# A change to a kernel

A Trainium2 kernel in raw Bass. Each change is traced through the code before it is run; then its result is given, and at the end why.

## The inputs

From the reference program:

~~~python
kernel_name = 'mk_xattn_ffn_d4_seqx_r8_a59b2f'
~~~

The reference program's inputs, by name, type and shape:

~~~text
x: float32 [32, 128, 128]
ctx_1024: float32 [32, 128, 128]
L0_xattn_Wg: float32 [128, 8]
L0_xattn_bg: float32 [8]
L0_xattn_W1: float32 [8, 128, 512]
L0_xattn_b1: float32 [8, 512]
L0_xattn_W2: float32 [8, 512, 128]
L0_xattn_b2: float32 [8, 128]
L0_ffn_centroids: float32 [8, 128]
L0_ffn_routing_bias: float32 [8]
L0_ffn_Wfc_r: float32 [8, 512, 128]
L0_ffn_Wproj_r: float32 [8, 128, 512]
L0_ffn_Wfc_sh: float32 [2, 512, 128]
L0_ffn_Wproj_sh: float32 [2, 128, 512]
L1_xattn_Wq: float32 [128, 128]
L1_xattn_bq: float32 [128]
L1_xattn_Wk: float32 [128, 128]
L1_xattn_bk: float32 [128]
L1_xattn_Wv: float32 [128, 128]
L1_xattn_bv: float32 [128]
L1_xattn_Wo: float32 [128, 128]
L1_xattn_bo: float32 [128]
L1_ffn_gate_w: float32 [8, 128]
L1_ffn_fc1_w: float32 [8, 512, 128]
L1_ffn_fc1_b: float32 [8, 1, 512]
L1_ffn_fc2_w: float32 [8, 512, 128]
L1_ffn_fc2_b: float32 [8, 1, 128]
L2_xattn_w_concat: float32 [128, 128]
L2_ffn_weight: float32 [128, 128]
L2_ffn_bias: float32 [128]
L3_xattn_Wq: float32 [16, 128, 8]
L3_xattn_Wk: float32 [16, 128, 8]
L3_xattn_Wv: float32 [16, 128, 8]
L3_xattn_Wo: float32 [128, 128]
L3_ffn_router_w: float32 [32, 128]
L3_ffn_router_bias: float32 [32]
L3_ffn_gate_w: float32 [32, 128, 128]
L3_ffn_up_w: float32 [32, 128, 128]
L3_ffn_down_w: float32 [32, 128, 128]
L3_ffn_sgate_w: float32 [512, 128]
L3_ffn_sup_w: float32 [512, 128]
L3_ffn_sdown_w: float32 [128, 512]
~~~

## The kernel

This version passes the check below. Parts that the changes do not touch are left out, as marked.

~~~python
from contextlib import ExitStack
import numpy as np
import concourse.bass as bass
from concourse import mybir
F32 = mybir.dt.float32
F32R = mybir.dt.float32r
BF16 = mybir.dt.bfloat16
F16 = mybir.dt.float16
FP8 = mybir.dt.float8e4
U32 = mybir.dt.uint32
I32 = mybir.dt.int32
ALU = mybir.AluOpType
ACT = mybir.ActivationFunctionType
AX = mybir.AxisListType
D = 128
TILES = 32
N = TILES * D
CH = 512
CHUNKS = N // CH
TPC = CH // D
PAIRS = CHUNKS // 2
EPS = 1e-5
EP = 40
MAXE = 36
HEADS = 16
HD = D // HEADS
PIECES = 3
GROUPS = HEADS // 4
OCT = 8
HR = D // OCT
# ... lines 31 to 36 left out
        self.sem, self.base, self.per, self.slots = sem, base, per, slots
        self.credit = per * slots
    def done(self, i):
        return i * self.per + (self.base + self.per * (1 + self.slots))
    def free(self, i):
        return i * self.per + (self.base + self.per)
class Chain:
    def __init__(self, sem):
        self.sem, self.count = sem, 0
    def __call__(self, eng, instruction):
        self.count += 1
        instruction.then_inc(self.sem, 1)
        eng.wait_ge(self.sem, self.count)
class Core:
    def __init__(self, nc, ctx):
        self.nc, self.ctx, self.counters, self.chains, self.idle = nc, ctx, {}, {}, {}
        self.passed = ctx.enter_context(nc.semaphore("s_passed"))
    def sb(self, name, shape, dt=F32, ctx=None):
        return (ctx or self.ctx).enter_context(self.nc.sbuf_tensor(name, shape, dt))
    def ps(self, name, ctx, shape=(128, CH), dt=F32):
        return ctx.enter_context(self.nc.psum_tensor(name, list(shape), dt))
    def counter(self, name, items, per=1, slots=2):
        if name not in self.counters:
            made = sum(n not in SOFTWARE for n in (*self.counters, *self.idle))
            if name not in self.idle and (name in SOFTWARE or made < SEMAPHORES):
                self.idle[name] = [self.ctx.enter_context(self.nc.semaphore(f"s_{name}")), 0]
            old = name if name in self.idle else next(n for n in self.idle if n not in SOFTWARE)
            self.counters[name] = self.idle.pop(old)
        sem, base = self.counters[name]
        self.counters[name][1] += (items + slots) * per
        return Counter(sem, base, per, slots)
# ... lines 68 to 70 left out
    def chain(self, name):
        if name not in self.chains:
            self.chains[name] = Chain(self.ctx.enter_context(self.nc.semaphore(f"s_{name}")))
        return self.chains[name]
def cols(i, n=CH):
    return bass.ds(i * n, n)
# ... lines 77 to 82 left out
def setup_phase(k, x, ctxT, router_w, router_b, logits, turned_bias):
    nc = k.nc
    with ExitStack() as here:
        stage = k.sb("ctx_stage", [128, CHUNKS, CH], F32, here)
        wr = k.sb("router_w", [D, 8], F32, here)
        br = k.sb("router_b", [128, 8], F32, here)
        bst = k.sb("first_bst", [128, TILES, 6], F32, here)
        agg = k.sb("first_agg", [128, TILES, 2], F32, here)
        std, rstd, shift = (k.sb(f"first_{w}", [128, TILES], F32, here) for w in ("std", "rstd", "shift"))
        ps = [k.ps(f"ps_logit{u}", here) for u in range(2)]
        loaded = k.counter("loaded", 2, 16, slots=0)
        arrived = [k.counter(f"arrived{c}", 1, 16, slots=0) for c in range(CHUNKS)]
        x_in = [k.counter(f"tokens_in{c}", 1, 16, slots=0) for c in range(CHUNKS)]
        high = k.counter("high", CHUNKS, slots=0)
        scored = k.counter("scored", CHUNKS, slots=0)
        kept = k.counter("kept", CHUNKS, slots=0)
        stats = k.counter("stats", CHUNKS, slots=0)
        merged = k.counter("merged", CHUNKS, slots=0)
        rooted = k.counter("rooted", CHUNKS, slots=0)
        inverted = k.counter("inverted", CHUNKS, slots=0)
        placed = k.counter("shifted", CHUNKS, slots=0)
        eps_ready = k.counter("eps_ready", 1, slots=0)
        made = k.chain("constants")
# ... lines 106 to 108 left out
        def _(sp):
            sp.dma_start(wr[:], router_w).then_inc(loaded.sem, 16)
            sp.dma_start(br[:], router_b.partition_broadcast(128)).then_inc(loaded.sem, 16)
# ... lines 112 to 118 left out
            zeros = k.xn[:].rearrange("p s n -> p (s n)").bitcast(F32)
# ... lines 120 to 127 left out
        def _(pool):
            pool.memset(k.eps[:], EPS).then_inc(eps_ready.sem, 1)
            pool.memset(k.xn[:].rearrange("p s n -> p (s n)")[:, :BLANK // 128 * DW].bitcast(F32), 0.0) \
                .then_inc(cleared.sem, 1)
            made(pool, pool.memset(k.rows[:, :, D:], 0.0))
            made(pool, pool.iota(k.slot[:], [[D, TPC]], base=0, channel_multiplier=1,
                                 allow_small_or_imprecise_dtypes=True))
            made(pool, pool.memset(k.ident[:], 0.0))
            made(pool, pool.affine_select(out=k.ident[:], in_=k.ident[:], compare_op=ALU.not_equal, fill=1.0,
                                          base=0, pattern=[[-1, D]], channel_multiplier=1))
        @block.scalar
        def _(act):
            nc.scalar.preload_act_table_set("sqrt_and_others")
            act.wait_ge(eps_ready.sem, eps_ready.done(0))
            for c in range(CHUNKS + 1):
                if c < CHUNKS:
                    part = cols(c, TPC)
                    act.wait_ge(merged.sem, merged.done(c))
                    act.activation(std[:, part], agg[:, part, 1], ACT.Sqrt, bias=k.eps[:]).then_inc(rooted.sem, 1)
                if c >= 1:
                    act.wait_ge(placed.sem, placed.done(c - 1))
                    for i in range((c - 1) * TPC, c * TPC):
                        act.activation(k.rows[:, i, :D], k.X[:, cols(i, D)], ACT.Identity, bias=shift[:, i:i + 1],
                                       scale=rstd[:, i:i + 1])
        @block.vector
        def _(dve):
            def place(c):
                part = cols(c, TPC)
                dve.wait_ge(rooted.sem, rooted.done(c))
                dve.reciprocal(rstd[:, part], std[:, part]).then_inc(inverted.sem, 1)
                dve.wait_ge(inverted.sem, inverted.done(c))
                dve.scalar_tensor_tensor(shift[:, part], agg[:, part, 0], -1.0, rstd[:, part], ALU.mult, ALU.mult) \
                    .then_inc(placed.sem, 1)
            dve.wait_ge(loaded.sem, loaded.done(1))
            for c in range(CHUNKS):
                dve.wait_ge(x_in[c].sem, x_in[c].done(0))
                for i in range(c * TPC, c * TPC + TPC):
                    done = dve.bn_stats(bst[:, i], k.X[:, cols(i, D)])
                done.then_inc(stats.sem, 1)
                dve.wait_ge(arrived[c].sem, arrived[c].done(0))
                hi, lo = (k.context[:, cols(c, TPC), part, :] for part in range(2))
                tok = stage[:, c].rearrange("p (t q) -> p t q", q=D)
                dve.tensor_copy(hi, tok).then_inc(high.sem, 1)
                dve.wait_ge(stats.sem, stats.done(c))
                for i in range(c * TPC, c * TPC + TPC):
                    done = dve.bn_aggr(agg[:, i], bst[:, i])
                done.then_inc(merged.sem, 1)
                dve.wait_ge(high.sem, high.done(c))
                dve.tensor_tensor(lo, tok, hi.bitcast(F32), ALU.subtract)
                dve.wait_ge(scored.sem, scored.done(c))
                dve.tensor_tensor(
                    logits[:, cols(c, TPC * 8)].rearrange("p (t e) -> p t e", e=8),
                    ps[c % 2][:, :TPC * 8].rearrange("p (t e) -> p t e", e=8),
                    br[:].unsqueeze(1).to_broadcast([128, TPC, 8]), ALU.add).then_inc(kept.sem, 1)
                if c >= 1:
                    place(c - 1)
            place(CHUNKS - 1)
        @block.tensor
        def _(pe):
            pe.wait_ge(loaded.sem, loaded.done(1))
            for c in range(CHUNKS):
                pe.wait_ge(arrived[c].sem, arrived[c].done(0))
                if c >= 2:
                    pe.wait_ge(kept.sem, kept.done(c - 2))
                for t in range(TPC):
                    last = pe.matmul(ps[c % 2][:, 8 * t:8 * t + 8], stage[:, c, D * t:D * t + D], wr[:],
                                     start=True, stop=True, skip_group_check=True)
# ... lines 195 to 468 stand in the diff
DW = D + PAY
BLANK = 9 * CH
BLANKS = 3
IN_ROWS = 4 * BLANK
LAST_E = 32
LAST_TILES = 96
LAST_BLANK = 8 * CH
LAST_BLANKS = 6
ROUND = 1.5 * 2.0 ** 30
CUT = 63
OUT_ROWS = TOP * N + 95 * 256
def send_rows(k, pool, rows, count, sem):
    for i in range(TILES):
        for j in range(count):
            pool.indirect_dma_start(k.in_rows[:], bass.IndirectOffsetOnAxis(ap=k.sent_to[:, j, i:i + 1], axis=0),
                                    rows[:, i], None).then_inc(sem, 16)
def route_phase(k, name, E, top, logits, rule, blocks, size=CH, bias=None, cap=None):
    nc = k.nc
    W = TILES * E
    L = TILES * (top if cap else 1)
    PARTS = N // size
    sort = E > 8
    tpb = size // D
    with ExitStack() as here:
        work = k.sb(f"{name}_work", [128, W], F32, here)
        val = k.sb(f"{name}_val", [128, W], F32, here)
        eq = k.sb(f"{name}_eq", [128, W], F32, here)
        picks = k.sb(f"{name}_picks", [128, top, W], F32, here)
        best8 = k.sb(f"{name}_best8", [128, TILES, 8], F32, here) if sort else None
        which8 = k.sb(f"{name}_which8", [128, TILES, 8], U32, here) if sort else None
        tops = k.sb(f"{name}_tops", [128, top, TILES], F32, here)
        rev = k.sb(f"{name}_rev", [128, E], F32, here)
        red = k.sb(f"{name}_red", [128, TILES], F32, here)
        before = k.sb(f"{name}_before", [128, 128], BF16, here)
# ... lines 503 to 523 left out
        ps_in = [k.ps(f"{name}_ps_in{b}", here) for b in range(banks)]
        ps_all = [k.ps(f"{name}_ps_all{b}", here) for b in range(banks)]
        ps_tab = k.ps(f"{name}_ps_tab", here)
        br = k.sb(f"{name}_br", [128, E], F32, here) if bias is not None else None
        loaded = k.counter("loaded", 1, 16) if bias is not None else None
        curves = 2 if rule == "sigmoid" else 1 if rule == "logits" else 1
        shifted = k.counter("shifted", curves)
        curved = k.counter("curved", curves)
        const = k.chain("constants")
        link = k.chain("dve_steps")
# ... lines 534 to 543 left out
        if bias is not None:
            @block.sync
            def _(sp):
                sp.nop().then_inc(loaded.sem, loaded.credit)
                sp.dma_start(br[:], bias.partition_broadcast(128)).then_inc(loaded.sem, 16)
                sp.wait_ge(loaded.sem, loaded.done(0))
        @block.gpsimd
        def _(pool):
            pool.nop().then_inc(ready.sem, ready.credit)
# ... lines 553 to 560 left out
            const(pool, pool.iota(k.rows[:, :, D:D + top], [[top * D, TILES], [1, top]], base=0,
# ... lines 562 to 570 left out
            pool.nop().then_inc(ready.sem, 1)
        @block.scalar
        def _(act):
            act.nop().then_inc(curved.sem, curved.credit)
            act.wait_ge(shifted.sem, shifted.done(0))
            if rule == "sigmoid":
                act.activation(val[:], logits[:], ACT.Sigmoid)
                act.activation(work[:], eq[:], ACT.Sigmoid).then_inc(curved.sem, 1)
                act.wait_ge(shifted.sem, shifted.done(1))
# ... lines 580 to 585 left out
        def _(pe):
            pe.nop().then_inc(counted.sem, counted.credit)
# ... lines 588 to 603 left out
        def _(dve):
            for s in (shifted, masks_ready):
                dve.nop().then_inc(s.sem, s.credit)
            if bias is not None:
                dve.wait_ge(loaded.sem, loaded.done(0))
            if rule == "sigmoid":
                dve.tensor_tensor(v3(eq[:]), v3(logits[:]),
                                              br[:].unsqueeze(1).to_broadcast([128, TILES, E]), ALU.add) \
                                                  .then_inc(shifted.sem, 1)
# ... lines 613 to 731 left out
def moe_phase(k, name, kind, E, top, blocks, w_dram, bias=None, shared=0, fixed=0):
# ... lines 733 to 746 left out
    with ExitStack() as here:
# ... lines 748 to 758 left out
        if shared:
# ... lines 760 to 766 left out
            high = k.counter("shared_high", shared, slots=0)
            low = k.counter("shared_low", shared, slots=0)
# ... lines 769 to 780 left out
        placed = k.counter("rows_placed", blocks, slots=0)
        link = k.chain("dve_steps")
        turned = k.counter("x_turned", blocks, slots=0)
        kept = k.counter("x_kept", blocks, slots=0)
# ... lines 785 to 792 left out
        def _(sp):
# ... lines 794 to 831 left out
        def _(pool):
# ... lines 833 to 844 left out
        def _(pe):
# ... lines 846 to 927 left out
        def _(act):
# ... lines 929 to 961 left out
        def _(dve):
# ... lines 963 to 997 left out
            def place(b):
                row = xr[:, b % ROWS_IN]
                mine = slice(b * TPB, b * TPB + TPB)
                dve.wait_ge(x_in[b % ROWS_IN].sem, x_in[b % ROWS_IN].done(b // ROWS_IN))
                if b > 0:
                    dve.wait_ge(placed.sem, placed.done(b - 1))
                link(dve, dve.scalar_tensor_tensor(home[:], row[:, :, D + 4], k.expert_at[:, b:b + 1], row[:, :, D],
                                                   ALU.not_equal, ALU.add))
                dve.copy_predicated(k.ids[:, mine], k.used[:, mine], home[:]).then_inc(placed.sem, 1)
# ... lines 1007 to 1025 left out
def gated_phase(k, name, E, top, w_dram, shared, choice, out):
# ... lines 1027 to 1029 left out
    HALF = TILES // 2
    NT = LAST_TILES
    NP = NT // 2
# ... lines 1033 to 1036 left out
    XIN, YOUT, GOT = 6, 4, 4 * TPC
    HROWS = HALF * top
    with ExitStack() as here:
# ... lines 1040 to 1056 left out
        got = [choice.rows[v // TPC][:, v % TPC] for v in range(GOT)]
        last_norm = choice.last
        psa = [k.ps(f"{name}_psa{u}", here, (128, 2 * CH)) for u in range(2)]
        psb = [k.ps(f"{name}_psb{u}", here, (128, 2 * CH)) for u in range(2)]
# ... lines 1061 to 1065 left out
        link = k.chain("dve_steps")
# ... lines 1067 to 1083 left out
        turned = k.counter("x_turned", 2 * NP, slots=0)
        kept = k.counter("x_kept", 2 * NP, slots=0)
# ... lines 1086 to 1090 left out
        last = k.counter("pair_second", 2 * NP, slots=0)
        ykept = k.counter("pair_rows", 2 * NP, slots=0)
        gathered = [k.counter(f"rows_back{v}", 2 * HALF * top // GOT, 32, slots=0) for v in range(GOT // 2)]
        weighed = k.counter("row_weighed", 2 * HALF * top, slots=0)
# ... lines 1095 to 1107 left out
        def _(sp):
# ... lines 1109 to 1134 left out
        def _(pool):
# ... lines 1136 to 1155 left out
        def _(pe):
# ... lines 1157 to 1193 left out
            def expert_places(n):
                _, found = nc.values_load_multi_w_load_instructions(
# ... lines 1196 to 1198 left out
            def one(p, stage):
# ... lines 1200 to 1224 left out
                else:
# ... lines 1226 to 1228 left out
                    for u, n in enumerate(tiles):
                        done = pe.matmul(psr[p % 2][:, cols(u, D)], ht[:, p % 2, cols(u, D)],
                                         wres[:, UP:][:, bass.ds(expert.pop(n), D)], start=True, stop=True,
                                         skip_group_check=True)
# ... lines 1233 to 1445 left out
    scale = float(np.float32(1.0) / np.float32(np.sqrt(np.float32(HD))))
# ... lines 1447 to 1453 left out
        ring = k.sb(f"{name}_ring", [128, 2, GROUPS, 4, 2 * D], F32R, here)
# ... lines 1455 to 1480 left out
        n_loads = (5 if stable else 1) + (3 if project else 0)
        loaded = k.counter("loaded", n_loads, 16)
# ... lines 1483 to 1499 left out
        shift = k.counter("shift", (GROUPS - stable) * TILES)
# ... lines 1501 to 1615 left out
            def split(i, u, q):
                c, n, m = chunk(i, u), i * 8 + (4 * u + q), i * 4 + (2 * u + q)
                out, ready, free = (mov, mov_ready, mov_out) if q == 0 else (flat, stat_ready, stat_out)
                pool.wait_ge(piece_out.sem, piece_out.done(n))
                pool.sem_inc(k.passed, 1)
                pool.wait_ge(free.sem, free.free(c))
                pool.sem_inc(k.passed, 1)
                pool.tensor_copy(out[:, 0], ptmp).then_inc(tmp_high.sem, 1)
                pool.wait_ge(tmp_high.sem, tmp_high.done(m))
                pool.tensor_tensor(out[:, 1], ptmp, out[:, 0].bitcast(F32), ALU.subtract).then_inc(ready.sem, 1)
# ... lines 1626 to 1790 left out
            def take(i, j):
                act.wait_ge(oturned.sem, oturned.done(batch(i, j)))
                act.wait_ge(oproj.sem, oproj.free(batch(i, j)))
                act.activation(ot[:, j % 2], psr[:, :D], ACT.Copy).then_inc(otaken.sem, 1)
# ... lines 1795 to 1888 left out
            def normalise(i, j):
                n = batch(i, j)
                dve.wait_ge(rawturned.sem, rawturned.done(n))
                o = psr[:, 2 * D:].rearrange("p (h v) -> p h v", v=HR)
                dve.wait_ge(onorm.sem, onorm.free(n))
                dve.reciprocal(rs[:, j % 2], o[:, :, HD]).then_inc(inverse.sem, 1)
                dve.wait_ge(inverse.sem, inverse.done(n))
                dve.wait_ge(oturned.sem, oturned.free(n))
                dve.tensor_tensor(ost[:, j % 2].rearrange("p (h d) -> p h d", d=HD), o[:, :, :HD],
                                            spread(rs[:, j % 2], HD), ALU.mult).then_inc(onorm.sem, 1)
# ... lines 1899 to 1929 left out
        self.shift = k.sb(f"{name}_shift", [128, 2, TPC], F32, ctx) if by_act else None
        self.placed = k.counter(f"{name}_shifted", CHUNKS, slots=0) if by_act else None
        self.bst, self.agg = small("bst", 6), small("agg", 2)
        self.root, self.log, self.var, self.fix, self.rstd = (small(w) for w in ("root", "log", "var", "fix", "rstd"))
        self.stats = k.counter(f"{name}_stats", tiles, slots=0)
        self.merged = k.counter(f"{name}_merged", tiles, slots=0)
        self.logged = k.counter(f"{name}_logged", CHUNKS, slots=0)
        self.rooted = k.counter(f"{name}_rooted", CHUNKS, slots=0)
        self.steps = 6 if by_act else 5
        self.refined = k.counter(f"{name}_refined", self.steps * CHUNKS, slots=0)
        self.normed = k.counter(f"{name}_normed", CHUNKS, slots=0)
        self.turned = k.counter(f"{name}_turned", CHUNKS, slots=0)
    def statistics(self, dve, c, first, count):
        for t in range(first, first + count):
            if c >= 2:
                dve.wait_ge(self.merged.sem, self.merged.done((c - 2) * TPC + t))
            dve.bn_stats(self.bst[:, c % 2, t], self.k.X[:, cols(c * TPC + t, D)]).then_inc(self.stats.sem, 1)
        dve.wait_ge(self.stats.sem, self.stats.done(c * TPC + first + count - 1))
        if c >= 2 and first == 0:
            dve.wait_ge(self.normed.sem, self.normed.done(c - 2))
        for t in range(first, first + count):
            dve.bn_aggr(self.agg[:, c % 2, t], self.bst[:, c % 2, t]).then_inc(self.merged.sem, 1)
# ... lines 1952 to 1984 left out
    def scale(self, act, c):
        u = c % 2
        act.wait_ge(self.placed.sem, self.placed.done(c))
        if c >= 1:
            act.wait_ge(self.turned.sem, self.turned.done(c - 1))
        for t in range(TPC):
            last = act.activation(self.xhat[:, t], self.k.X[:, cols(c * TPC + t, D)], ACT.Identity,
                                  bias=self.shift[:, u, t:t + 1], scale=self.rstd[:, u, t:t + 1])
        last.then_inc(self.normed.sem, 1)
# ... lines 1994 to 2001 left out
        self.bst, self.agg, self.root, self.log = earlier.bst, earlier.agg, earlier.root, earlier.log
        self.var, self.fix, self.rstd = earlier.var, earlier.fix, earlier.rstd
        self.shift = shift
        self.steps = 6
        self.placed = k.counter("nd_shifted", CHUNKS, slots=0)
        self.stats = k.counter("nd_stats", TILES, slots=0)
        self.merged = k.counter("nd_merged", TILES, slots=0)
        self.logged = k.counter("nd_logged", CHUNKS, slots=0)
        self.rooted = k.counter("nd_rooted", CHUNKS, slots=0)
        self.refined = k.counter("nd_refined", self.steps * CHUNKS, slots=0)
        self.normed = k.counter("nd_normed", CHUNKS, slots=0)
        self.turned = k.counter("nd_turned", CHUNKS, slots=0)
    def statistics(self, dve, c, first, count):
        if c == 0 and first == 0:
            dve.wait_ge(self.earlier.merged.sem, self.earlier.merged.done(TILES - 1))
            dve.wait_ge(self.earlier.normed.sem, self.earlier.normed.done(CHUNKS - 1))
        ChunkNorm.statistics(self, dve, c, first, count)
# ... lines 2019 to 2022 left out
    def scale(self, act, c):
        u = c % 2
        act.wait_ge(self.placed.sem, self.placed.done(c))
        if c >= 4:
            act.wait_ge(self.sent[c % 4].sem, self.sent[c % 4].done(TPC * TOP - 1))
            act.wait_ge(self.turned.sem, self.turned.done(c - 4))
        for t in range(TPC):
            last = act.activation(self.places[c % 4][:, t], self.k.X[:, cols(c * TPC + t, D)], ACT.Identity,
                                  bias=self.shift[:, u, t:t + 1], scale=self.rstd[:, u, t:t + 1])
        last.then_inc(self.normed.sem, 1)
# ... lines 2033 to 2044 left out
    def take(self, words):
        self.at += words
        return self.area[:, self.at - words:self.at]
# ... lines 2048 to 2050 left out
        E = LAST_E
        self.k, self.E = k, E
        kept = Kept(k.kept)
        k.got = kept.take(2 * TPC * 2 * D).rearrange("p (s t d) -> p s t d", s=2, t=TPC)
# ... lines 2055 to 2058 left out
        self.rows = [wide[:, :CH].rearrange("p (t d) -> p t d", d=D), wide[:, CH:].rearrange("p (t d) -> p t d", d=D),
                     k.xh4, flat.rearrange("p (t d) -> p t d", d=D)]
        self.small = kept.take(D)
        self.wr, self.br, self.rev = (kept.take(E) for _ in range(3))
# ... lines 2063 to 2071 left out
        self.shift = kept.take(2 * TPC).rearrange("p (u t) -> p u t", t=TPC)
# ... lines 2073 to 2075 left out
        self.scored = self.small
# ... lines 2077 to 2087 left out
        self.link = k.chain("dve_steps")
        self.sent = [k.counter(f"y_out{v}", 2 * TPC * TOP, 16, slots=0) for v in range(4)]
        self.last = LastNorm(k, self.shift, self.rows, self.sent, earlier)
        self.router_in = k.counter("router_in", 2, 16, slots=0)
        self.ready = k.counter("choice_ready", 1, slots=0)
        self.columns = k.counter("columns_kept", CHUNKS, slots=0)
        self.routed = k.counter("logits", CHUNKS, slots=0)
        self.logits_kept = k.counter("logits_kept", CHUNKS, slots=0)
        self.shifted = k.counter("shifted", CHUNKS, slots=0)
# ... lines 2097 to 2099 left out
        self.placed = k.counter("rows_placed", CHUNKS, slots=0)
# ... lines 2101 to 2107 left out
        made, E = self.k.chain("constants"), self.E
# ... lines 2109 to 2116 left out
        k, last = self.k, self.last
# ... lines 2118 to 2127 left out
        E = self.E
# ... lines 2129 to 2155 left out
        k, E, link, last, by_tile, every_tile = self.k, self.E, self.link, self.last, self.by_tile, self.every_tile
# ... lines 2157 to 2219 left out
        for first, shift, slots in ((0, 44, (3, 4)), (2, 46, (2, 3))):
# ... lines 2221 to 2242 left out
    scale = float(np.float32(1.0) / np.float32(np.sqrt(np.float32(HD))))
# ... lines 2244 to 2246 left out
    SLOTS = 3
# ... lines 2248 to 2254 left out
        ring = k.sb(f"{name}_ring", [128, SLOTS, GROUPS, 4, 2 * D], F32R, here)
        k.kept = k.sb("kept", [128, Choice.WORDS], F32, here)
# ... lines 2257 to 2267 left out
        got = k.got
        x8 = choice.small.bitcast(FP8)
        x16, o16 = k.xo16[:, 0], k.xo16[:, 1]
        wq = k.sb(f"{name}_wq", [D, D], F16, here)
        bq = k.sb(f"{name}_bq", [128, D], F32, here)
# ... lines 2273 to 2275 left out
        wf, step = k.scratch[:, :D], k.scratch[:, D:2 * D]
# ... lines 2277 to 2288 left out
        before = ChunkNorm(k, "na", None, xh4, kept=choice.norm_area)
        middle = ChunkNorm(k, "nb", here, xh5, by_act=True)
        after = ChunkNorm(k, "nc", here, xh6)
        loaded = k.counter("loaded", 7, 16, slots=0)
        brought = [k.counter(f"brought{u}", PAIRS, 16, slots=0) for u in range(2)]
# ... lines 2294 to 2303 left out
        wquant = k.counter("wquant", 1, slots=0)
# ... lines 2305 to 2314 left out
        rounded = k.counter("rounded", CHUNKS, slots=0)
# ... lines 2316 to 2340 left out
        link = k.chain("dve_steps")
        choice.begin_counting(before)
        last = choice.last
# ... lines 2344 to 2488 left out
            def add_returned(c, first):
                m = 2 * (c - 2) + first // 2
                if first == 0:
                    pool.wait_ge(brought[c % 2].sem, brought[c % 2].done(c // 2))
                for j in range(2):
                    for t in range(first, first + 2):
                        i = c * TPC + t
                        row = got[:, c % 2, t, cols(j, D)]
                        last = pool.tensor_scalar(row, row, k.gates[:, j, i:i + 1], None, ALU.mult)
                last.then_inc(weighed_rows.sem, 1)
                pool.wait_ge(weighed_rows.sem, weighed_rows.done(m))
                x = k.X[:, cols(2 * c + first // 2, 2 * D)].rearrange("p (t d) -> p t d", d=D)
                for j in range(2):
                    pool.tensor_tensor(x, x, got[:, c % 2, first:first + 2, cols(j, D)], ALU.add) \
                        .then_inc(added_rows.sem, 1)
                    if j == 0:
                        pool.wait_ge(added_rows.sem, added_rows.done(2 * m))
# ... lines 2506 to 2790 left out
            def take(n):
                act.wait_ge(oturned.sem, oturned.done(n))
                if n >= 2:
                    act.wait_ge(oproj.sem, oproj.done(n - 2))
                act.activation(ot[:, n % 2], psr[:, :D], ACT.Copy).then_inc(otaken.sem, 1)
# ... lines 2796 to 2874 left out
            def normalise(n):
                dve.wait_ge(rawturned.sem, rawturned.done(n))
                o = psr[:, 2 * D:].rearrange("p (h v) -> p h v", v=HR)
                if n >= 2:
                    dve.wait_ge(onorm.sem, onorm.done(n - 2))
                dve.reciprocal(rs[:, n % 2], o[:, :, HD]).then_inc(inverse.sem, 1)
                dve.wait_ge(inverse.sem, inverse.done(n))
                if n >= 2:
                    dve.wait_ge(oturned.sem, oturned.done(n - 2))
                dve.tensor_tensor(ost[:, n % 2].rearrange("p (h d) -> p h d", d=HD), o[:, :, :HD],
                                  spread(rs[:, n % 2], HD), ALU.mult).then_inc(onorm.sem, 1)
# ... lines 2886 to 2981 left out
        k.X = k.sb("X", [128, N])
        k.rows = k.sb("Y", [128, TILES, DW])
        k.Y = k.rows[:].rearrange("p t w -> p (t w)")[:, :N]
        with ExitStack() as same:
            k.columns = k.sb("columns", [128, 2, N], F32, same)
        k.xn = k.sb("xn", [128, 2, N], F32R)
        k.ident = k.sb("ident", [D, D])
        k.sent_to = k.sb("sent_to", [128, TOP, TILES], U32)
        k.gates = k.sb("gates", [128, TOP, TILES])
# ... lines 2991 to 2995 left out
        k.eps = k.sb("eps", [128, 1])
# ... lines 2997 to 3094 left out
    got = np.asarray(result.results[0]["out_x"])
    return np.ascontiguousarray(got.reshape(D, TILES, D).transpose(1, 0, 2))
~~~

## The check

Each version is built for the chip and then run in the instruction-level simulator with its race detector on. The run must end, and the outputs must be finite and agree with the reference within bounds. A version can fail by a data race, a semaphore race, a deadlock, NaN or inf, wrong values, a read of memory that it has not written, or a refusal by the build. The simulator fills memory that was never written with NaN and refuses most reads of bytes that still belong to an earlier tile. The race detector takes semaphore waits and drains, with what follows from them, as order. Queue order serves between TensorE's matmuls and transposes, except in the row-tile case below; on another engine it does not order a compute instruction's write after an earlier compute instruction's read, whatever the distance. It also counts as data races, when nothing orders them, two engines on one PSUM bank and 32-partition quadrant, reads included; two matmuls from different row tiles of one tiling mode into one bank and quadrant; and two Pool instructions in which different Q7 cores both read or both write the same 16 partitions, the cores being counted from each operand's start partition. A wait on an engine's compute instruction covers its earlier compute instructions. Most reads of SBUF or PSUM bytes last written under another tensor's name are refused, padding included.

## Change 1, to the kernel above

~~~diff
--- before.py
+++ after.py
@@ -195,274 +195,169 @@
                 last.then_inc(scored.sem, 1)
 def returned_rows(k, c, count):
     return k.out_rows[c * CH * count:(c + 1) * CH * count].rearrange("(t p j) d -> p t (j d)", p=D, j=count)
-def add_rows(k, dve, got, brought, weighed, c, count):
-    for m in range(TPC * count):
-        j, t = divmod(m, TPC)
-        n, i = c * TPC * count + m, c * TPC + t
-        if m == 0:
-            dve.wait_ge(brought.sem, brought.done(c // 2))
-        if j > 0:
-            dve.wait_ge(weighed.sem, weighed.done(n - TPC))
-        dve.scalar_tensor_tensor(k.X[:, cols(i, D)], got[:, t, cols(j, D)], k.gates[:, j, i:i + 1],
-                                 k.X[:, cols(i, D)], ALU.mult, ALU.add).then_inc(weighed.sem, 1)
-def norm_phase(k, name, add_y=False, routed=0, add_xn=False, router=None, quant=None, rows=False, columns=True):
+def norm_phase(k, name, routed=0, add_xn=False, router=None, rows=False, columns=True):
     nc = k.nc
-    turns = bool(columns or router or quant)
+    SLOTS = 4
     with ExitStack() as here:
-        ystage = k.sb(f"{name}_ystage", [128, 2, CH], F32, here) if add_y else None
-        got = k.sb(f"{name}_got", [128, 2, TPC, routed * D], F32, here) if routed else None
-        bst = k.sb(f"{name}_bst", [128, 2, TPC, 6], F32, here)
-        agg = k.sb(f"{name}_agg", [128, 2, TPC, 2], F32, here)
-        mv = k.sb(f"{name}_mv", [128, TILES * 2], F32, here)
-        var = k.sb(f"{name}_var", [128, TILES], F32, here)
-        std = k.sb(f"{name}_std", [128, TILES], F32, here)
-        rstd = k.sb(f"{name}_rstd", [128, TILES], F32, here)
+        got = k.sb(f"{name}_got", [128, SLOTS, TPC, routed * D], F32, here) if routed else None
+        bst = k.sb(f"{name}_bst", [128, TILES, 6], F32, here)
+        agg = k.sb(f"{name}_agg", [128, TILES, 2], F32, here)
+        std, rstd, shift = (k.sb(f"{name}_{w}", [128, TILES], F32, here) for w in ("std", "rstd", "shift"))
         ring = None if rows else k.sb(f"{name}_xn", [128, 4, TPC, D], F32, here)
-        xs = k.sb(f"{name}_xs", [128, 2, CH], F32, here)
-        psa = [k.ps(f"{name}_psa{u}", here) for u in range(2)]
+        xs = k.sb(f"{name}_xs", [128, 2, CH], F32, here) if router else None
         psb = [k.ps(f"{name}_psb{u}", here) for u in range(2)]
         psl = [k.ps(f"{name}_psl{u}", here) for u in range(2)]
-        staged = k.counter("staged", CHUNKS * add_y)
-        returned = k.counter("returned", CHUNKS * add_y)
-        added = k.counter("added", CHUNKS * add_y)
-        brought = [k.counter(f"brought{u}", PAIRS, 16) if routed else None for u in range(2)]
-        weighed = k.counter("row_weighed", TILES * routed)
-        stats = k.counter("stats", CHUNKS)
-        merged = k.counter("merged", CHUNKS)
-        kept_mv = k.counter("kept_mv", CHUNKS)
-        var_eps = k.counter("var_eps", 1)
-        rooted = k.counter("rooted", 1)
-        inverted = k.counter("inverted", 1)
-        normed = k.counter("normed", CHUNKS, slots=4)
-        turned = k.counter("turned", CHUNKS * turns, slots=4)
-        taken = k.counter("taken", CHUNKS * turns)
-        high = k.counter("high", CHUNKS * bool(columns or quant))
-        low = k.counter("low", CHUNKS * bool(columns or quant))
-        scored = k.counter("scored", CHUNKS * bool(router or quant))
-        kept = k.counter("kept", CHUNKS * bool(router or quant))
-        rounded = k.counter("rounded", CHUNKS * bool(quant))
-        xn_added = k.counter("xn_added", CHUNKS, slots=4) if add_xn else None
-        wquant = k.counter("wquant", int(bool(quant)))
-        link = k.chain("dve_steps")
+        brought = [k.counter(f"brought{u}", CHUNKS // SLOTS, 16, slots=0) if routed else None for u in range(SLOTS)]
+        weighed = k.counter("row_weighed", TILES * routed, slots=0)
+        stats = k.counter("stats", CHUNKS, slots=0)
+        merged = k.counter("merged", CHUNKS, slots=0)
+        rooted = k.counter("rooted", CHUNKS, slots=0)
+        inverted = k.counter("inverted", CHUNKS, slots=0)
+        placed = k.counter("shifted", CHUNKS, slots=0)
+        normed = k.counter("normed", CHUNKS, slots=0)
+        turned = k.counter("turned", CHUNKS, slots=0)
+        taken = k.counter("taken", CHUNKS * bool(router), slots=0)
+        high = k.counter("high", CHUNKS * columns, slots=0)
+        low = k.counter("low", CHUNKS * columns, slots=0)
+        scored = k.counter("scored", CHUNKS * bool(router), slots=0)
+        kept = k.counter("kept", CHUNKS * bool(router), slots=0)
         n_loads = 0
         if router:
             wr_dram, br_dram, E, logits = router
             wr = k.sb(f"{name}_wr", [D, E], F32, here)
-            br = k.sb(f"{name}_br", [128, E], F32, here)
-            n_loads = 1 if br_dram is None else 2
-        if quant:
-            w_dram, b_dram = quant
-            n_loads = 2
-            wf = k.sb(f"{name}_wf", [D, D], F32, here)
-            step = k.sb(f"{name}_step", [D, D], F32, here)
-            wq = k.sb(f"{name}_wq", [D, D], F16, here)
-            bq = k.sb(f"{name}_bq", [D, 1], F32, here)
-            x8 = k.sb(f"{name}_x8", [128, 2, CH], FP8, here)
-            x16 = k.sb(f"{name}_x16", [128, 2, CH], F16, here)
-            o16 = k.sb(f"{name}_o16", [128, 2, CH], F16, here)
-        loaded = k.counter("loaded", n_loads, 16) if n_loads else None
+            n_loads = 1
+        loaded = k.counter("loaded", n_loads, 16, slots=0) if n_loads else None
         block = here.enter_context(nc.Block())
-        def normal(u, t, c):
+        def normal(c, t):
             if rows:
                 return k.rows[:, c * TPC + t, :D]
-            return ring[:, u, t]
+            return ring[:, c % 4, t]
         if n_loads or routed:
             @block.sync
             def _(sp):
-                if n_loads:
-                    sp.nop().then_inc(loaded.sem, loaded.credit)
                 if router:
                     sp.dma_start(wr[:], wr_dram).then_inc(loaded.sem, 16)
-                    if br_dram is not None:
-                        sp.dma_start(br[:], br_dram.partition_broadcast(128)).then_inc(loaded.sem, 16)
-                if quant:
-                    sp.dma_start(wf[:], w_dram).then_inc(loaded.sem, 16)
-                    sp.dma_start(bq[:], b_dram).then_inc(loaded.sem, 16)
                 if routed:
-                    for u in range(2):
-                        sp.nop().then_inc(brought[u].sem, brought[u].credit)
                     for c in range(CHUNKS):
-                        if c >= 2:
-                            sp.wait_ge(weighed.sem, weighed.done((c - 1) * TPC * routed - 1))
-                        sp.dma_start(got[:, c % 2], returned_rows(k, c, routed)).then_inc(brought[c % 2].sem, 16)
+                        if c >= SLOTS:
+                            sp.wait_ge(weighed.sem, weighed.done((c - SLOTS + 1) * TPC * routed - 1))
+                        sp.dma_start(got[:, c % SLOTS], returned_rows(k, c, routed)).then_inc(brought[c % SLOTS].sem, 16)
                 if n_loads:
                     sp.wait_ge(loaded.sem, loaded.done(n_loads - 1))
         @block.scalar
         def _(act):
-            for s in (staged, rooted, taken, rounded) + (() if quant else (high,)):
-                act.nop().then_inc(s.sem, s.credit)
             nc.scalar.preload_act_table_set("sqrt_and_others")
-            if add_y:
-                with act.Fori(0, PAIRS) as it:
-                    for u in range(2):
-                        c = it * 2 + u
-                        act.wait_ge(returned.sem, returned.free(c))
-                        act.sem_inc(k.passed, 1)
-                        act.activation(ystage[:, u], k.Y[:, cols(c)], ACT.Copy).then_inc(staged.sem, 1)
-            act.wait_ge(var_eps.sem, var_eps.done(0))
-            act.activation(std[:], var[:], ACT.Sqrt).then_inc(rooted.sem, 1)
-            if not turns:
-                return
-            with act.Fori(0, PAIRS) as it:
-                for u in range(2):
-                    c = it * 2 + u
-                    act.wait_ge(turned.sem, turned.done(c))
-                    if columns or quant:
-                        act.wait_ge(low.sem, low.free(c))
-                    if router:
-                        act.wait_ge(scored.sem, scored.free(c))
-                    act.activation(xs[:, u], psb[u][:], ACT.Copy).then_inc(taken.sem, 1)
-                    if columns and not quant:
-                        act.sem_inc(k.passed, 1)
-                        act.activation(k.xn[:, 0, cols(c)], psb[u][:], ACT.Copy).then_inc(high.sem, 1)
-                if quant:
-                    for u in range(2):
-                        c = it * 2 + u
-                        act.wait_ge(scored.sem, scored.done(c))
-                        act.wait_ge(kept.sem, kept.free(c))
-                        act.activation(o16[:, u], psl[u][:], ACT.Copy).then_inc(rounded.sem, 1)
+            def root(c):
+                part = cols(c, TPC)
+                act.wait_ge(merged.sem, merged.done(c))
+                act.activation(std[:, part], agg[:, part, 1], ACT.Sqrt, bias=k.eps[:]).then_inc(rooted.sem, 1)
+            def scale(c):
+                act.wait_ge(placed.sem, placed.done(c))
+                if c >= 4 and not rows:
+                    act.wait_ge(turned.sem, turned.done(c - 4))
+                for t in range(TPC):
+                    i = c * TPC + t
+                    done = act.activation(normal(c, t), k.X[:, cols(i, D)], ACT.Identity, bias=shift[:, i:i + 1],
+                                          scale=rstd[:, i:i + 1])
+                done.then_inc(normed.sem, 1)
+            def take(c):
+                act.wait_ge(turned.sem, turned.done(c))
+                if router:
+                    if c >= 2:
+                        act.wait_ge(scored.sem, scored.done(c - 2))
+                        if columns:
+                            act.wait_ge(low.sem, low.done(c - 2))
+                    act.activation(xs[:, c % 2], psb[c % 2][:], ACT.Copy).then_inc(taken.sem, 1)
+                if columns:
+                    act.activation(k.xn[:, 0, cols(c)], psb[c % 2][:], ACT.Copy).then_inc(high.sem, 1)
+            for c in range(CHUNKS + 1):
+                if c < CHUNKS:
+                    root(c)
+                if c >= 1:
+                    scale(c - 1)
+                    take(c - 1)
         @block.tensor
         def _(pe):
-            for s in (returned, turned, scored):
-                pe.nop().then_inc(s.sem, s.credit)
-            if turns:
-                if add_y:
-                    with pe.Fori(0, PAIRS) as it:
-                        for u in range(2):
-                            c = it * 2 + u
-                            pe.wait_ge(staged.sem, staged.done(c))
-                            pe.wait_ge(added.sem, added.free(c))
-                            for t in range(TPC):
-                                last = pe.transpose(psa[u][:, D * t:D * t + D], ystage[:, u, D * t:D * t + D], k.ident[:])
-                            last.then_inc(returned.sem, 1)
-                if n_loads:
-                    pe.wait_ge(loaded.sem, loaded.done(n_loads - 1))
-                if quant:
-                    pe.wait_ge(wquant.sem, wquant.done(0))
-                for i2 in range(PAIRS // 2):
-                    for w in range(2):
-                        for u in range(2):
-                            c = i2 * 4 + (2 * w + u)
-                            free = high if columns and not quant else taken
-                            pe.wait_ge(normed.sem, normed.done(c))
-                            pe.wait_ge(free.sem, free.free(c))
-                            for t in range(TPC):
-                                last = pe.transpose(psb[u][:, D * t:D * t + D], normal(2 * w + u, t, c), k.ident[:])
-                            last.then_inc(turned.sem, 1)
-                        for u in range(2):
-                            c = i2 * 4 + (2 * w + u)
-                            if router:
-                                pe.wait_ge(taken.sem, taken.done(c))
-                                pe.wait_ge(kept.sem, kept.free(c))
-                                for t in range(TPC):
-                                    last = pe.matmul(psl[u][:, E * t:E * t + E], xs[:, u, D * t:D * t + D], wr[:],
-                                                     start=True, stop=True, skip_group_check=True)
-                                last.then_inc(scored.sem, 1)
-                            if quant:
-                                pe.wait_ge(low.sem, low.done(c))
-                                pe.wait_ge(rounded.sem, rounded.free(c))
-                                pe.matmul(psl[u][:], wq[:], x16[:, u], start=True, stop=True).then_inc(scored.sem, 1)
+            if n_loads:
+                pe.wait_ge(loaded.sem, loaded.done(n_loads - 1))
+            for c in range(CHUNKS):
+                pe.wait_ge(normed.sem, normed.done(c))
+                if c >= 2 and router:
+                    pe.wait_ge(taken.sem, taken.done(c - 2))
+                if c >= 2 and columns:
+                    pe.wait_ge(high.sem, high.done(c - 2))
+                    if not router:
+                        pe.wait_ge(low.sem, low.done(c - 2))
+                for t in range(TPC):
+                    last = pe.transpose(psb[c % 2][:, D * t:D * t + D], normal(c, t), k.ident[:])
+                last.then_inc(turned.sem, 1)
+                if router:
+                    pe.wait_ge(taken.sem, taken.done(c))
+                    if c >= 2:
+                        pe.wait_ge(kept.sem, kept.done(c - 2))
+                    for t in range(TPC):
+                        last = pe.matmul(psl[c % 2][:, E * t:E * t + E], xs[:, c % 2, D * t:D * t + D], wr[:],
+                                         start=True, stop=True, skip_group_check=True)
+                    last.then_inc(scored.sem, 1)
         if add_xn:
             @block.gpsimd
             def _(pool):
-                pool.nop().then_inc(xn_added.sem, xn_added.credit)
                 for c in range(CHUNKS):
                     pool.wait_ge(normed.sem, normed.done(c))
                     here_x = k.X[:, cols(c)].rearrange("p (t d) -> p t d", d=D)
-                    pool.tensor_tensor(here_x, here_x, k.rows[:, c * TPC:c * TPC + TPC, :D], ALU.add) \
-                        .then_inc(xn_added.sem, 1)
-                pool.wait_ge(xn_added.sem, xn_added.done(CHUNKS - 1))
+                    pool.tensor_tensor(here_x, here_x, k.rows[:, c * TPC:c * TPC + TPC, :D], ALU.add)
         @block.vector
         def _(dve):
-            for s in (added, weighed, stats, merged, kept_mv, var_eps, inverted, normed, low, kept, wquant) + \
-                    ((high,) if quant else ()):
-                dve.nop().then_inc(s.sem, s.credit)
-            if n_loads:
-                dve.wait_ge(loaded.sem, loaded.done(n_loads - 1))
-            if quant:
-                link(dve, dve.tensor_scalar(wf[:], wf[:], 448.0, -448.0, ALU.min, ALU.max))
-                link(dve, dve.tensor_scalar(step[:].bitcast(U32), wf[:].bitcast(U32), 0x7F800000, None,
-                                            ALU.bitwise_and))
-                link(dve, dve.tensor_scalar(step[:], step[:], 2.0 ** -6, 1.5 * 2.0 ** 20, ALU.max, ALU.mult))
-                link(dve, dve.tensor_tensor(wf[:], wf[:], step[:], ALU.add))
-                dve.tensor_tensor(wq[:], wf[:], step[:], ALU.subtract).then_inc(wquant.sem, 1)
-            for it in range(PAIRS):
-                chunks = [(u, it * 2 + u) for u in range(2)]
-                if add_y:
-                    for u, c in chunks:
-                        dve.wait_ge(returned.sem, returned.done(c))
-                        dve.tensor_tensor(k.X[:, cols(c)], k.X[:, cols(c)], psa[u][:], ALU.add).then_inc(added.sem, 1)
-                for u, c in chunks:
-                    add_rows(k, dve, got[:, u] if routed else None, brought[u], weighed, c, routed)
-                for u, c in chunks:
-                    if add_y:
-                        dve.wait_ge(added.sem, added.done(c))
-                    if routed:
-                        dve.wait_ge(weighed.sem, weighed.done((c + 1) * TPC * routed - 1))
-                    dve.wait_ge(merged.sem, merged.free(c))
-                    for t in range(TPC):
-                        last = dve.bn_stats(bst[:, u, t], k.X[:, bass.ds(c * CH + D * t, D)])
-                    last.then_inc(stats.sem, 1)
-                for u, c in chunks:
-                    dve.wait_ge(stats.sem, stats.done(c))
-                    dve.wait_ge(kept_mv.sem, kept_mv.free(c))
-                    for t in range(TPC):
-                        last = dve.bn_aggr(agg[:, u, t], bst[:, u, t])
-                    last.then_inc(merged.sem, 1)
-                for u, c in chunks:
-                    dve.wait_ge(merged.sem, merged.done(c))
-                    dve.tensor_copy(mv[:, cols(c, TPC * 2)], agg[:, u].rearrange("p t s -> p (t s)")) \
-                        .then_inc(kept_mv.sem, 1)
-            dve.wait_ge(kept_mv.sem, kept_mv.done(CHUNKS - 1))
-            dve.tensor_scalar(var[:], mv[:].rearrange("p (t s) -> p t s", s=2)[:, :, 1], EPS, None,
-                                          ALU.add).then_inc(var_eps.sem, 1)
-            dve.wait_ge(rooted.sem, rooted.done(0))
-            dve.reciprocal(rstd[:], std[:]).then_inc(inverted.sem, 1)
-            dve.wait_ge(inverted.sem, inverted.done(0))
-            def normalise(w):
-                for u in range(2):
-                    c = 2 * w + u
-                    if turns and not rows:
-                        dve.wait_ge(turned.sem, turned.free(c))
-                    for t in range(TPC):
-                        last = dve.tensor_scalar(normal(2 * (w % 2) + u, t, c), k.X[:, bass.ds(c * CH + D * t, D)],
-                                                 mv[:, bass.ds(c * (TPC * 2) + 2 * t, 1)],
-                                                 rstd[:, bass.ds(c * TPC + t, 1)], ALU.subtract, ALU.mult)
-                    last.then_inc(normed.sem, 1)
-            def split(w):
-                chunks = [(u, 2 * w + u) for u in range(2)]
-                for u, c in chunks:
-                    if columns or quant:
+            def add_returned(c):
+                for m in range(TPC * routed):
+                    j, t = divmod(m, TPC)
+                    n, i = c * TPC * routed + m, c * TPC + t
+                    if m == 0:
+                        dve.wait_ge(brought[c % SLOTS].sem, brought[c % SLOTS].done(c // SLOTS))
+                    if j > 0:
+                        dve.wait_ge(weighed.sem, weighed.done(n - TPC))
+                    dve.scalar_tensor_tensor(k.X[:, cols(i, D)], got[:, c % SLOTS, t, cols(j, D)],
+                                             k.gates[:, j, i:i + 1], k.X[:, cols(i, D)], ALU.mult, ALU.add) \
+                        .then_inc(weighed.sem, 1)
+            def statistics(c):
+                if routed:
+                    dve.wait_ge(weighed.sem, weighed.done((c + 1) * TPC * routed - 1))
+                for i in range(c * TPC, c * TPC + TPC):
+                    done = dve.bn_stats(bst[:, i], k.X[:, cols(i, D)])
+                done.then_inc(stats.sem, 1)
+            def merge(c):
+                dve.wait_ge(stats.sem, stats.done(c))
+                for i in range(c * TPC, c * TPC + TPC):
+                    done = dve.bn_aggr(agg[:, i], bst[:, i])
+                done.then_inc(merged.sem, 1)
+            def place(c):
+                part = cols(c, TPC)
+                dve.wait_ge(rooted.sem, rooted.done(c))
+                dve.reciprocal(rstd[:, part], std[:, part]).then_inc(inverted.sem, 1)
+                dve.wait_ge(inverted.sem, inverted.done(c))
+                dve.scalar_tensor_tensor(shift[:, part], agg[:, part, 0], -1.0, rstd[:, part], ALU.mult, ALU.mult) \
+                    .then_inc(placed.sem, 1)
+            def split(c):
+                if columns:
+                    dve.wait_ge(high.sem, high.done(c))
+                    source = psb[c % 2][:]
+                    if router:
                         dve.wait_ge(taken.sem, taken.done(c))
-                    if quant:
-                        dve.tensor_copy(x8[:, u], xs[:, u], saturate=False).then_inc(high.sem, 1)
-                        dve.wait_ge(high.sem, high.done(c))
-                        dve.wait_ge(scored.sem, scored.free(c))
-                        dve.tensor_copy(x16[:, u], x8[:, u]).then_inc(low.sem, 1)
-                    elif columns:
-                        dve.wait_ge(high.sem, high.done(c))
-                        dve.tensor_tensor(k.xn[:, 1, cols(c)], xs[:, u], k.xn[:, 0, cols(c)].bitcast(F32),
-                                                  ALU.subtract).then_inc(low.sem, 1)
-                if quant:
-                    for u, c in chunks:
-                        dve.wait_ge(rounded.sem, rounded.done(c))
-                        dve.tensor_scalar(k.Y[:, cols(c)], o16[:, u], bq[:], None, ALU.add).then_inc(kept.sem, 1)
+                        source = xs[:, c % 2]
+                    dve.tensor_tensor(k.xn[:, 1, cols(c)], source, k.xn[:, 0, cols(c)].bitcast(F32), ALU.subtract) \
+                        .then_inc(low.sem, 1)
                 if router:
-                    for u, c in chunks:
-                        dve.wait_ge(scored.sem, scored.done(c))
-                        out = logits[:, cols(c, TPC * E)]
-                        if br_dram is None:
-                            dve.tensor_copy(out, psl[u][:, :TPC * E]).then_inc(kept.sem, 1)
-                        else:
-                            dve.tensor_tensor(out.rearrange("p (t e) -> p t e", e=E),
-                                                       psl[u][:, :TPC * E].rearrange("p (t e) -> p t e", e=E),
-                                                       br[:].unsqueeze(1).to_broadcast([128, TPC, E]), ALU.add) \
-                                                           .then_inc(kept.sem, 1)
-            normalise(0)
-            for w in range(PAIRS):
-                if w + 1 < PAIRS:
-                    normalise(w + 1)
-                split(w)
+                    dve.wait_ge(scored.sem, scored.done(c))
+                    dve.tensor_copy(logits[:, cols(c, TPC * E)], psl[c % 2][:, :TPC * E]).then_inc(kept.sem, 1)
+            for c in range(CHUNKS + 2):
+                if c < CHUNKS:
+                    add_returned(c)
+                    statistics(c)
+                    merge(c)
+                if 1 <= c <= CHUNKS:
+                    place(c - 1)
+                if c >= 2:
+                    split(c - 2)
 NBLOCKS = 96
 TOP = 4
 PAY = 8
~~~

### Trace

1. Hunk contents, in order.
- `add_rows` goes; its body moves into a closure `add_returned`.
- The `norm_phase` signature loses `add_y` and `quant`, and `SLOTS = 4` appears.
- `got` grows from 2 to 4 slots. `bst` and `agg` become full length (`TILES`), `shift` is new, `mv`, `var` and `psa` go, and `xs` exists only with a router.
- All counters become `slots=0`; `brought` becomes four counters; `rooted`, `inverted` and `placed` count chunks.
- SP loads `got[:, c % SLOTS]`.
- ScalarE gets `root`, `scale` and `take`, and now writes the normalised rows.
- TensorE is one loop over `psb[c % 2]` and `psl[c % 2]`.
- Pool loses `xn_added`.
- VectorE is a pipeline: `add_returned`/`statistics`/`merge` of c, `place(c-1)`, `split(c-2)`.

2. Counter arithmetic. With `slots=0`, `done(i)` is `base + per*(i+1)`, and the base later advances by `items*per`. A count that differs from the true increments would hang a later phase, so each is counted with CHUNKS = 8 and TPC = 4.
- `weighed`: 4*routed per chunk, 32*routed in all, which is `TILES * routed`.
- `stats`, `merged`, `rooted`, `inverted`, `placed`, `normed`, `turned`: one per chunk, 8 each. TensorE now transposes unconditionally, so `turned` is 8 whatever the flags.
- `taken`, `scored`, `kept`: under `if router`, declared `CHUNKS * bool(router)`.
- `high`, `low`: under `if columns`, declared `CHUNKS * columns`.
- `loaded`: one DMA, `n_loads = 1`. `brought[u]`: chunks u and u+4, two DMAs, `CHUNKS // SLOTS` = 2.
All agree. About 18 names are live, against 29 in `setup_phase` (8 `arrived`, 8 `tokens_in`, 13 others if all stay live), so the semaphore pool is not stretched.

3. `got` slots. Does chunk 4 overwrite slot 0 too early? SP waits `weighed.done((c - SLOTS + 1) * TPC * routed - 1)`: at c=4 this is `done(4*routed - 1)`, the last add of chunk 0; at c=7 it is `done(16*routed - 1)`, the last of chunk 3. That wait covers VectorE's earlier reads as well. The second DMA on `brought[0]` is issued only after VectorE passed the first one's full 16, so no partial increments mix, which is the hazard the Trainium skill names on its DMA page for two transfers in flight on one semaphore. VectorE at c=4 waits `brought[0].done(1)`, base + 32. Right.

4. VectorE hazards on X, `bst` and `agg`. For j > 0, `weighed.done(n - TPC)` covers the previous j on the same tile. `statistics(c)` waits for the last add of the chunk, `merge(c)` waits `stats.done(c)`, and neither `bst` nor `agg` is reused. `place(c)` reads `agg[:, part, 0]`, written by the same engine, after `rooted.done(c)`. ScalarE increments `rooted` only after `merged.done(c)`, so the read is ordered. `reciprocal` to `shift` is closed by `inverted.done(c)`.

5. ScalarE reads. `root(c)` takes its bias from `k.eps[:]`, which Pool writes in `setup_phase`, an earlier block. `scale(c)` reads `shift` and `rstd` after `placed.done(c)`, which follows the `inverted` wait. It reads X after `merged`, itself after `weighed`. A [128,1] scale and bias are legal on an activation, and `Identity` is filler in the sqrt set. With `rows` each chunk has its own place in `k.rows`; otherwise `ring[:, c % 4]` waits `turned.done(c - 4)`.

6. PSUM bank `psb[c % 2]`. Its readers are ScalarE (`xs`, then `k.xn`) and, without a router, VectorE in `split`. Could the two engines read one bank at once? VectorE first waits `high.done(c)`, and that activation is ScalarE's last read of the chunk. Could TensorE rewrite the bank at c+2? It waits `taken.done(c - 2)` with a router, `high.done(c - 2)` with columns, and `low.done(c - 2)` when VectorE is the reader. With a router VectorE reads `xs` instead. Every combination is covered; with neither flag nothing reads the bank.

7. `xs[c % 2]` and `psl[c % 2]`. `take(c)` waits `scored.done(c - 2)` for the matmuls and `low.done(c - 2)` for VectorE's subtract. The matmuls wait `taken.done(c)` and `kept.done(c - 2)`, and VectorE copies after `scored.done(c)`. The subtract has at most one PSUM input. The four PSUM tensors take four banks.

8. Deadlock, run by hand. VectorE trip 0: add, stats, merge 0. ScalarE trip 0: root 0. VectorE trip 1: merge 1, then place 0, which needs root 0. ScalarE trip 1: root 1, scale 0, take 0; TensorE turns 0 after normed 0. VectorE trip 2: merge 2, place 1 (root 1 precedes take 0, so it has run or can run), split 0 (high 0, from ScalarE's trip 1, and scored 0, from TensorE's matmuls after taken 0). A middle trip: ScalarE trip 5 does root 5, scale 4, take 4, and take 4 needs low 2 and scored 2. VectorE's split 2 is in trip 4, needing high 2 from ScalarE's trip 3. TensorE at chunk 4 needs taken 2 and kept 2, both earlier. Tail: VectorE trip 8 does place 7 and split 6, trip 9 does split 7; ScalarE trip 8 does scale 7 and take 7, needing low 5 from trip 7. No cycle.

9. Pool add. It waits `normed.done(c)`, which covers ScalarE's four reads of X and writes of `k.rows`; VectorE's accesses to that chunk precede it through `merged`. TensorE only reads `k.rows`. The removal of `xn_added`, increments and final wait, leaves the last add, like the others, with no increment. Does the next block see it? `setup_phase` likewise ends with ScalarE writes of `k.rows` that carry no increment, so order there must come from the block's end; its code is not printed, nor is whether Pool is treated the same. This stays a small open risk.

10. Hidden callers. Calls of `norm_phase` stand in left-out lines, so a router bias still being passed, or another user of `add_rows`, cannot be excluded; nothing printed shows one. `bias` on `route_phase` shows the bias handled there for one rule.

11. Numerics and space. `x*rstd - mean*rstd` replaces `(x-mean)*rstd`, with only rounding-level change, as `setup_phase` computes it. `got` grows by 4 KiB times `routed`, partly offset; the total cannot be formed.

12. Weighing. No printed line yields a certain fault. The riskiest new access is VectorE's direct read of `psb[c % 2]` beside ScalarE and TensorE, closed by `high.done(c)` and `low.done(c - 2)`. Residual risks are the uncounted last Pool add and the unseen callers. The forecast is a pass.

Verdict before the run: it passes the check (chance of passing: 86 in 100).

### Result

The version passed the check. It also gave the right result on a Trainium2 chip.

## Why change 1 passed

A near version deadlocked:

~~~text
DeadlockException: Deadlock detected!
simulate(): machine quiescent with 58 timeline(s) still parked — deadlock:
  core 0 I-12100: parked on SemWait { wait: SyncWait { sync_type: semaphore, id: 168, ant_name: Some("s_turned"), wait_mode: sem_ge_imm, wait_value: Some(18), wait_reg: None }, receive_overhead_ns: 8 }
  core 0 I-12168: parked on SemWait { wait: SyncWait { sync_type: semaphore, id: 169, ant_name: Some("s_taken"), wait_mode: sem_ge_imm, wait_value: Some(17), wait_reg: None }, receive_overhead_ns: 29 }
[cut]
~~~

From that version to this one:

~~~diff
--- before.py
+++ after.py
@@ -217,9 +217,9 @@
         normed = k.counter("normed", CHUNKS, slots=0)
         turned = k.counter("turned", CHUNKS, slots=0)
-        taken = k.counter("taken", CHUNKS, slots=0)
-        high = k.counter("high", CHUNKS, slots=0)
-        low = k.counter("low", CHUNKS, slots=0)
-        scored = k.counter("scored", CHUNKS, slots=0)
-        kept = k.counter("kept", CHUNKS, slots=0)
+        taken = k.counter("taken", CHUNKS * bool(router), slots=0)
+        high = k.counter("high", CHUNKS * columns, slots=0)
+        low = k.counter("low", CHUNKS * columns, slots=0)
+        scored = k.counter("scored", CHUNKS * bool(router), slots=0)
+        kept = k.counter("kept", CHUNKS * bool(router), slots=0)
         n_loads = 0
         if router:
~~~

The likeliest break is the counter bookkeeping. `counter` advances its stored base by `(items + slots) * per` for every declaration, and the next phase under the same name waits from that base. With `slots=0` there are no credit nops, so the declared items must equal the real increments; this rule comes from the code.

In the new `norm_phase`, `taken`, `scored` and `kept` are incremented only under `if router`, and `high` and `low` only under `if columns`. The declarations `CHUNKS * bool(router)` and `CHUNKS * columns` therefore add 8 or 0, exactly as the increments do.

The near version declared `CHUNKS` for all five. A call without a router raises the base of `taken` by 8 with no increment behind it. The message fits: `s_taken` is awaited at 17, which is `done(0)` for base 16, and `s_turned` at 18, which is `done(1)` for base 16. Likely TensorE waits for `taken.done(0)` before its matmuls, while ScalarE, past `take(0)`, waits for `turned.done(1)`. ScalarE has incremented `taken`, but from a value below the base. The message names neither engine, and the calls of `norm_phase` are not printed.

Inside one call, the PSUM handover holds: `high.done(c)` keeps VectorE off `psb` until ScalarE's last read, and TensorE waits for `taken`, `high` or `low` of `c - 2`.

The trace in hindsight. The forecast was right. Step 2 decided it: it matched each declared count to its increments under the same flag, and said a mismatch would hang a later phase, which is the near version's failure.

One number in step 2 is false: "13 others if all stay live". The printed `setup_phase` makes 10 counters besides `arrived` and `tokens_in`, so 26 rather than 29; `cleared`, whose creation is not printed, could make it 27. The finding does not depend on it. Step 2 is also too broad where it says that any count that differs would hang a later phase: a count declared too high does so, while one declared too low lets a later wait pass early.

Steps 9 and 10 left the end of the block and the callers open, on code that is not printed. The passing run settles that neither the uncounted last Pool add nor an unseen caller trips the check.

To carry over. When counters drop their credit slots and carry a base from one phase to the next, check that each declared item count carries the same condition as the increments, because a phase that declares more than it signals hangs a later wait.
